# A change to a kernel

A Trainium2 kernel in Tile for eight cores. Each change is traced through the code before it is run; then its result is given, and at the end why.

## The inputs

From the reference program:

~~~python
kernel_name = 'mk_flamingo_gated_d1_seqx_r8_37eb9a'
~~~

The reference program's inputs, by name, type and shape, before any split over the cores:

~~~text
x: bfloat16 [8, 100, 128]
ctx_512: bfloat16 [8, 1444, 64]
g_xattn: bfloat16 [1]
g_ffn: bfloat16 [1]
L0_xattn_Wq: bfloat16 [128, 1024]
L0_xattn_Wk: bfloat16 [64, 1024]
L0_xattn_Wv: bfloat16 [64, 1024]
L0_xattn_Wo: bfloat16 [1024, 128]
L0_xattn_bo: bfloat16 [128]
L0_ffn_w_gate: bfloat16 [352, 128]
L0_ffn_w_up: bfloat16 [352, 128]
L0_ffn_w_down: bfloat16 [128, 352]
~~~

## The kernel

This version passes the check below. Lines that stand in the diff are not repeated here, as marked.

~~~python
# ... lines 1 to 299 stand in the diff
~~~

## The check

Each version is built for the chip and then run in the instruction-level simulator with its race detector on. The run must end, and the outputs must be finite and agree with the reference within bounds. A version can fail by a data race, a semaphore race, a deadlock, NaN or inf, wrong values, a read of memory that it has not written, or a refusal by the build. The simulator fills memory that was never written with NaN and refuses most reads of bytes that still belong to an earlier tile. Tile gives a tile its slot at its first write; tiles of one tag take their slots in the order in which the code first writes them, while other ready work may be reordered; a deadlock over slots is found when the kernel is built.

## Change 1, to the kernel above

~~~diff
--- before.py
+++ after.py
@@ -1,299 +1,407 @@
+import math
 from concourse import bass, mybir
 from concourse.masks import make_identity
 F32 = mybir.dt.float32
 BF16 = mybir.dt.bfloat16
 F16 = mybir.dt.float16
 I32 = mybir.dt.int32
-U16 = mybir.dt.uint16
 ALU = mybir.AluOpType
 ACT = mybir.ActivationFunctionType
 AX = mybir.AxisListType
+ET = mybir.EngineType
 NB, N, D = 8, 100, 128
 M, C = 1444, 64
 MT, MR = 11, 36
 IF = 352
+IS = IF // 8
+ALL = ("core_a", "core_b", "hbm")
 def input_shard_spec():
     return {
-        "x": (("core_a", "core_b", "hbm"), None, None),
-        "ctx_512": (("core_a", "core_b", "hbm"), None, None),
+        "x": (ALL, None, None),
+        "ctx_512": (ALL, None, None),
+        "L0_ffn_w_gate": (ALL, None),
+        "L0_ffn_w_up": (ALL, None),
     }
+def b3(ap):
+    return ap.rearrange("p (b k) -> p b k", k=16)
 def kernel(tc, ins, outs):
     nc = tc.nc
     out = outs[0]
     x, ctx = ins["x"], ins["ctx_512"]
-    def quant(pool, src_ap, rows, nblk, dst_ap, name, tie, rstd=None):
-        w = nblk * 16
-        v3 = lambda ap: ap.rearrange("p (b k) -> p b k", k=16)
-        amax = pool.tile([128, nblk], F32, name=name + "_am")
-        nc.vector.tensor_reduce(out=amax[:rows], in_=v3(src_ap), axis=AX.X, op=ALU.max, apply_absolute_value=True)
-        sc = pool.tile([128, nblk], F32, name=name + "_sc")
-        if rstd is not None:
-            am2 = pool.tile([128, nblk], F32, name=name + "_am2")
-            nc.vector.tensor_scalar(out=am2[:rows], in0=amax[:rows], scalar1=rstd, scalar2=1.0 / 6.0, op0=ALU.mult, op1=ALU.mult)
-            nc.vector.tensor_scalar(out=sc[:rows], in0=am2[:rows], scalar1=1e-12, scalar2=None, op0=ALU.max)
-        else:
-            nc.vector.tensor_scalar(out=sc[:rows], in0=amax[:rows], scalar1=1.0 / 6.0, scalar2=1e-12, op0=ALU.mult, op1=ALU.max)
-        rs = pool.tile([128, nblk], F32, name=name + "_rs")
-        nc.vector.reciprocal(out=rs[:rows], in_=sc[:rows])
-        if tie:
-            nc.vector.tensor_scalar(out=rs[:rows], in0=rs[:rows], scalar1=1.0 - 2.0**-15, scalar2=None, op0=ALU.mult)
-        xn = pool.tile([128, w], F32, name=name + "_xn")
-        rb = rs[:rows].unsqueeze(2).to_broadcast([rows, nblk, 16])
-        if rstd is not None:
-            nc.vector.scalar_tensor_tensor(out=v3(xn[:rows]), in0=v3(src_ap), scalar=rstd, in1=rb, op0=ALU.mult, op1=ALU.mult)
-        else:
-            nc.vector.tensor_tensor(out=v3(xn[:rows]), in0=v3(src_ap), in1=rb, op=ALU.mult)
-        mg = pool.tile([128, w], BF16, name=name + "_mg")
-        ex = pool.tile([128, w], I32, name=name + "_ex")
-        nc.vector.tensor_scalar(out=ex[:rows], in0=xn[:rows].bitcast(I32), scalar1=0x7F800000, scalar2=None, op0=ALU.bitwise_and)
-        nc.vector.tensor_scalar(out=mg[:rows], in0=ex[:rows].bitcast(F32), scalar1=96.0, scalar2=96.0, op0=ALU.mult, op1=ALU.max)
-        t = pool.tile([128, w], BF16, name=name + "_t")
-        nc.vector.tensor_tensor(out=t[:rows], in0=xn[:rows], in1=mg[:rows], op=ALU.add)
-        q = pool.tile([128, w], BF16, name=name + "_q")
-        nc.vector.tensor_tensor(out=q[:rows], in0=t[:rows], in1=mg[:rows], op=ALU.subtract)
-        sb = sc[:rows].unsqueeze(2).to_broadcast([rows, nblk, 16])
-        nc.vector.tensor_tensor(out=v3(dst_ap), in0=v3(q[:rows]), in1=sb, op=ALU.mult)
+    V, S, G, T = nc.vector, nc.scalar, nc.gpsimd, nc.tensor
     with (
         tc.sbuf_pool(name="cst", bufs=1) as cp,
         tc.sbuf_pool(name="wrk", bufs=2) as wp,
-        tc.sbuf_pool(name="att", bufs=3) as ap_,
         tc.psum_pool(name="ps", bufs=1) as pp,
+        tc.manual_schedule(engines={ET.PE, ET.DVE, ET.Activation, ET.Pool, ET.SP}),
     ):
-        nc.scalar.preload_act_table_set("natural_log_exp_and_others")
-        x_sb = cp.tile([N, D], BF16, name="x_sb")
+        def sb(shape, dt, name):
+            return cp.tile(shape, dt, name=name)
+        def ms(shape, dt, name):
+            return pp.tile(shape, dt, name=name, tag="ms", bufs=2)
+        x_sb = sb([N, D], BF16, "x_sb")
+        ctx_c = sb([128, MT, C], BF16, "ctx_c")
+        wq = sb([128, 1024], BF16, "wq")
+        wk = sb([64, 1024], BF16, "wk")
+        wv = sb([64, 1024], BF16, "wv")
+        wo = sb([128, 8, D], BF16, "wo")
+        tl = sb([128, C + 1], BF16, "tl")
+        wgu = sb([2 * IS, D], BF16, "wgu")
+        wd = sb([128, IF], BF16, "wd")
+        gb = sb([128, 2], BF16, "gb")
+        bo = sb([N, D], BF16, "bo")
+        warm = sb([128, 512], BF16, "warm")
         nc.sync.dma_start(out=x_sb[:], in_=x[0])
-        ctx_c = cp.tile([128, MT, C], BF16, name="ctx_c")
-        nc.scalar.dma_start(out=ctx_c[:], in_=ctx[0, 0 : 128 * MT, :].rearrange("(p t) c -> p t c", t=MT))
-        wq_sb = cp.tile([128, 1024], BF16, name="wq_sb")
-        nc.sync.dma_start(out=wq_sb[:], in_=ins["L0_xattn_Wq"][:, :])
-        wkv_sb = cp.tile([128, 1024], BF16, name="wkv_sb")
-        nc.gpsimd.dma_start(out=wkv_sb[0:64, :], in_=ins["L0_xattn_Wk"][:, :])
-        nc.scalar.dma_start(out=wkv_sb[64:128, :], in_=ins["L0_xattn_Wv"][:, :])
-        tl = cp.tile([128, 2, C + 1], BF16, name="tl")
-        nc.vector.memset(tl[:], 0.0)
-        nc.vector.memset(tl[0:MR, 0, C : C + 1], 1.0)
-        nc.vector.memset(tl[64 : 64 + MR, 1, C : C + 1], 1.0)
-        nc.sync.dma_start(out=tl[0:MR, 0, 0:C], in_=ctx[0, 128 * MT : M, :])
-        nc.sync.dma_start(out=tl[64 : 64 + MR, 1, 0:C], in_=ctx[0, 128 * MT : M, :])
-        wo_sb = cp.tile([128, 8, D], BF16, name="wo_sb")
-        nc.sync.dma_start(out=wo_sb[:], in_=ins["L0_xattn_Wo"].rearrange("(p d) e -> d p e", d=128))
-        wgu = cp.tile([88, 2, 4, D], BF16, name="wgu")
-        nc.sync.dma_start(out=wgu[:, 0], in_=ins["L0_ffn_w_gate"].rearrange("(p t) k -> p t k", t=4))
-        nc.sync.dma_start(out=wgu[:, 1], in_=ins["L0_ffn_w_up"].rearrange("(p t) k -> p t k", t=4))
-        wd = cp.tile([128, IF], BF16, name="wd")
+        S.dma_start(out=wq[:, 0:256], in_=ins["L0_xattn_Wq"][:, 0:256])
+        V.memset(warm[:], 0.0)
+        V.memset(tl[:], 0.0)
+        V.memset(tl[0:MR, C : C + 1], 1.0)
+        V.memset(tl[64 : 64 + MR, C : C + 1], 1.0)
+        nc.sync.dma_start(out=ctx_c[:], in_=ctx[0, 0 : 128 * MT, :].rearrange("(p t) c -> p t c", t=MT))
+        S.dma_start(out=wk[:, :], in_=ins["L0_xattn_Wk"][:, :])
+        S.preload_act_table_set("natural_log_exp_and_others")
+        nc.sync.dma_start(out=wq[:, 256:1024], in_=ins["L0_xattn_Wq"][:, 256:1024])
+        nc.sync.dma_start(out=tl[0:MR, 0:C], in_=ctx[0, 128 * MT : M, :])
+        nc.sync.dma_start(out=tl[64 : 64 + MR, 0:C], in_=ctx[0, 128 * MT : M, :])
+        ident = sb([128, 128], BF16, "ident")
+        make_identity(nc, ident[:])
+        ident16 = sb([128, 128], F16, "ident16")
+        G.tensor_copy(out=ident16[:], in_=ident[:])
+        cst = sb([128, 3], F32, "cst")
+        G.memset(cst[:, 0:1], 1e-5)
+        G.memset(cst[:, 1:2], math.log(1e-12))
+        G.dma_start(out=wgu[0:IS], in_=ins["L0_ffn_w_gate"][:, :])
+        G.dma_start(out=wgu[IS : 2 * IS], in_=ins["L0_ffn_w_up"][:, :])
+        nc.sync.dma_start(out=wv[:], in_=ins["L0_xattn_Wv"][:, :])
+        nc.sync.dma_start(out=wo[:], in_=ins["L0_xattn_Wo"].rearrange("(p d) e -> d p e", d=128))
         nc.sync.dma_start(out=wd[:], in_=ins["L0_ffn_w_down"][:, :])
-        gb = cp.tile([128, 2], BF16, name="gb")
-        nc.gpsimd.dma_start(out=gb[:, 0:1], in_=ins["g_xattn"][:].partition_broadcast(128))
-        nc.gpsimd.dma_start(out=gb[:, 1:2], in_=ins["g_ffn"][:].partition_broadcast(128))
-        bo_b = cp.tile([N, D], BF16, name="bo_b")
-        nc.gpsimd.dma_start(out=bo_b[:], in_=ins["L0_xattn_bo"][:].partition_broadcast(N))
-        ident = cp.tile([128, 128], BF16, name="ident")
-        make_identity(nc, ident[:])
-        ident32 = cp.tile([128, 128], F32, name="ident32")
-        nc.gpsimd.tensor_copy(out=ident32[:], in_=ident[:])
-        ident16 = cp.tile([128, 128], F16, name="ident16")
-        nc.gpsimd.tensor_copy(out=ident16[:], in_=ident[:])
-        wk_bd = cp.tile([128, 8, 128], BF16, name="wk_bd")
-        nc.gpsimd.memset(wk_bd[:], 0.0)
-        wv_bd = cp.tile([128, 8, 128], BF16, name="wv_bd")
-        nc.gpsimd.memset(wv_bd[:], 0.0)
-        ctxT = cp.tile([128, MT + 1, 128], F16, name="ctxT")
-        nc.gpsimd.memset(ctxT[64:128], 0.0)
-        nc.gpsimd.memset(ctxT[0:64, MT, :], 0.0)
-        qt = cp.tile([128, 4, 400], F16, name="qt")
-        nc.gpsimd.memset(qt[64:128], 0.0)
-        ctxa = cp.tile([128, MT, C + 1], BF16, name="ctxa")
-        nc.gpsimd.memset(ctxa[:, :, C : C + 1], 1.0)
+        ctxT = sb([128, 7, 128], BF16, "ctxT")
+        G.memset(ctxT[64:128, 5:7, :], 0.0)
+        ctxa = sb([128, MT, C + 1], BF16, "ctxa")
+        G.memset(ctxa[:, :, C : C + 1], 1.0)
+        G.tensor_copy(out=ctxa[:, :, 0:C], in_=ctx_c[:])
+        NAT = 6
+        ats = [sb([128, 832], BF16, f"at{k}") for k in range(NAT)]
+        for k in range(NAT):
+            G.memset(ats[k][:, 600:832], 0.0)
+        G.dma_start(out=gb[:, 0:1], in_=ins["g_xattn"][:].partition_broadcast(128))
+        G.dma_start(out=gb[:, 1:2], in_=ins["g_ffn"][:].partition_broadcast(128))
+        G.dma_start(out=bo[:], in_=ins["L0_xattn_bo"][:].partition_broadcast(N))
+        wv_bd = sb([128, 8, 128], BF16, "wv_bd")
+        G.memset(wv_bd[:], 0.0)
+        ident32 = sb([128, 128], F32, "ident32")
+        G.tensor_copy(out=ident32[:], in_=ident[:])
+        wps = ms([128, 512], F32, "wps")
+        for _ in range(6):
+            T.matmul(wps[:], warm[:, 0:128], warm[:], start=True, stop=True)
         def ln_stats(src, name):
             st = wp.tile([N, 6], F32, name=name + "_st")
-            nc.vector.bn_stats(out=st[:], in_=src)
+            V.bn_stats(out=st[:], in_=src)
             mv = wp.tile([N, 2], F32, name=name + "_mv")
-            nc.vector.bn_aggr(out=mv[:], in_=st[:])
-            ve = wp.tile([N, 1], F32, name=name + "_ve")
-            nc.vector.tensor_scalar(out=ve[:], in0=mv[:, 1:2], scalar1=1e-5, scalar2=None, op0=ALU.add)
+            V.bn_aggr(out=mv[:], in_=st[:])
             ln = wp.tile([N, 1], F32, name=name + "_ln")
-            nc.scalar.activation(out=ln[:], in_=ve[:], func=ACT.Ln)
-            rstd = wp.tile([N, 1], F32, name=name + "_rs")
-            nc.scalar.activation(out=rstd[:], in_=ln[:], func=ACT.Exp, scale=-0.5)
-            return mv, rstd
-        mv1, rstd1 = ln_stats(x_sb[:], "l1")
-        xl = cp.tile([N, D], F16, name="xl")
-        nc.vector.tensor_scalar(out=xl[:], in0=x_sb[:], scalar1=mv1[:, 0:1], scalar2=rstd1[:], op0=ALU.subtract, op1=ALU.mult)
-        xlT_p = pp.tile([128, N], F16, name="xlT_p", tag="ms", bufs=1)
-        nc.tensor.transpose(xlT_p[:], xl[:], ident16[0:N, 0:N])
-        xlT = cp.tile([128, N], F16, name="xlT")
-        nc.scalar.copy(out=xlT[:], in_=xlT_p[:])
-        wqT = cp.tile([128, 8, 128], BF16, name="wqT")
-        mm = cp.tile([128, 8, 128], F16, name="mm")
-        wq_v = wq_sb[:].rearrange("p (q j e) -> p q j e", q=4, j=2)
-        wkv_v = wkv_sb[:].rearrange("p (q j e) -> p q j e", q=4, j=2)
-        def prep(q):
-            tp = pp.tile([128, 4, 128], BF16, name="tp", tag="pv", bufs=2)
+            S.activation(out=ln[:], in_=mv[:, 1:2], func=ACT.Ln, bias=cst[0:N, 0:1])
+            return mv, ln
+        mv1, ln1 = ln_stats(x_sb[:], "l1")
+        rstd1 = wp.tile([N, 1], F32, name="rstd1")
+        S.activation(out=rstd1[:], in_=ln1[:], func=ACT.Exp, scale=-0.5)
+        xl = sb([N, D], F16, "xl")
+        V.tensor_scalar(out=xl[:], in0=x_sb[:], scalar1=mv1[:, 0:1], scalar2=rstd1[:], op0=ALU.subtract, op1=ALU.mult)
+        wkT = sb([128, 8, 2, C], BF16, "wkT")
+        qt = sb([128, 4, 400], F16, "qt")
+        xlT = sb([128, N], F16, "xlT")
+        st = {}
+        def wk_tr(p0, p1):
+            t = ms([128, 8, C], BF16, "wktp")
+            for p in range(p0, p1):
+                T.transpose(t[:, p - p0, :], wk[:, 128 * p : 128 * p + 128], ident[0:64, 0:64])
+            st["wkt"] = t
+        def wk_ev(p0, p1, cpy):
+            n = p1 - p0
+            cpy(out=wkT[:, p0:p1], in_=st["wkt"][:, 0:n, :].unsqueeze(2).to_broadcast([128, n, 2, C]))
+        def q_mm(q):
+            t = ms([128, 2, N], F32, "qmp")
             for j in range(2):
-                nc.tensor.transpose(tp[:, j, :], wq_v[:, q, j], ident[:])
+                T.matmul(t[:, j, :], wq[:, 256 * q + 128 * j : 256 * q + 128 * j + 128], xlT[:], start=True, stop=True)
+            st["qmp"] = t
+        def q_ev(q, cpy):
+            qT = wp.tile([128, 2, N], F16, name="qT")
+            cpy(out=qT[:], in_=st["qmp"][:])
+            st["qT"] = qT
+        def qt_mm(q):
+            ab = [ms([128, 2, N], F32, "qpa"), ms([128, 2, N], F32, "qpb")]
             for j in range(2):
-                nc.tensor.transpose(tp[:, 2 + j, :], wkv_v[:, q, j], ident[:])
-            s = slice(2 * q, 2 * q + 2)
-            nc.vector.tensor_copy(out=wk_bd[0:64, s, 0:64], in_=tp[0:64, 2:4, 0:64])
-            nc.scalar.copy(out=wqT[:, s], in_=tp[:, 0:2])
-            nc.vector.tensor_copy(out=wk_bd[64:128, s, 64:128], in_=tp[64:128, 2:4, 0:64])
-            nc.vector.tensor_copy(out=wv_bd[0:64, s, 0:64], in_=tp[0:64, 2:4, 64:128])
-            nc.vector.tensor_copy(out=wv_bd[64:128, s, 64:128], in_=tp[64:128, 2:4, 64:128])
-            mp = pp.tile([128, 2, 128], F32, name="mp", tag="pv", bufs=2)
+                for r in range(2):
+                    sl = slice(64 * r, 64 * r + 64)
+                    T.matmul(
+                        ab[r][:, j, :], wkT[sl, 2 * q + j].rearrange("p two c -> p (two c)"), st["qT"][sl, j, :],
+                        start=True, stop=True,
+                    )
+            st["qp"] = ab
+        def qt_ev(q, cpys):
+            dst = qt[:, q, :].rearrange("p (j r n) -> p j r n", j=2, r=2)
+            for r in range(2):
+                cpys[r](out=dst[:, :, r, :], in_=st["qp"][r][:])
+        vcopy, scopy = V.tensor_copy, S.copy
+        wk_tr(0, 2)
+        cpp = pp.tile([128, 5, 128], BF16, name="cpp", tag="sc", bufs=2)
+        wk_ev(0, 2, scopy)
+        xlT_p = ms([128, N], F16, "xlT_p")
+        T.transpose(xlT_p[:], xl[:], ident16[0:N, 0:N])
+        vcopy(out=xlT[:], in_=xlT_p[:])
+        for g in range(5):
+            T.transpose(cpp[:, g, :], ctx_c[:, 2 * g : 2 * g + 2, :].rearrange("p t c -> p (t c)"), ident[:])
+        scopy(out=ctxT[:, 0:2, :], in_=cpp[:, 0:2, :])
+        q_mm(0)
+        q_ev(0, vcopy)
+        qt_mm(0)
+        qt_ev(0, (vcopy, scopy))
+        def ctx_rest():
+            c2 = pp.tile([128, 2, 128], BF16, name="c2", tag="sc", bufs=2)
+            T.transpose(c2[0:64, 0, :], ctx_c[:, 10, :], ident[:])
+            T.transpose(c2[0:64, 1, 0:MR], tl[0:MR, 0:C], ident[0:MR, 0:MR])
+            vcopy(out=ctxT[:, 2:5, :], in_=cpp[:, 2:5, :])
+            vcopy(out=ctxT[0:64, 5, :], in_=c2[0:64, 0, :])
+            vcopy(out=ctxT[64:128, 5, 0:MR], in_=c2[0:64, 1, 0:MR])
+            vcopy(out=ctxT[64:128, 6, 64 : 64 + MR], in_=c2[0:64, 1, 0:MR])
+        ctx_rest()
+        NG = 6
+        def score(i):
+            q, g = divmod(i, NG)
+            sc = pp.tile([128, 1024], F32, name="sc", tag="sc", bufs=2)
+            T.matmul(sc[:, 112:512], ctxT[0:64, g, :], qt[0:64, q, :], start=True, stop=True)
+            if g < 5:
+                w = 400
+                T.matmul(sc[:, 512:912], ctxT[64:128, g, :], qt[64:128, q, :], start=True, stop=True)
+            else:
+                w = 200
+                T.matmul(sc[:, 512:712], ctxT[64:128, 5, :], qt[64:128, q, 0:200], start=True, stop=False)
+                T.matmul(sc[:, 512:712], ctxT[64:128, 6, :], qt[64:128, q, 200:400], start=False, stop=True)
+            S.activation(out=ats[i % NAT][:, 0 : 400 + w], in_=sc[:, 112 : 512 + w], func=ACT.Exp, scale=0.125)
+        pv = {}
+        def pvmm(i):
+            q, g = divmod(i, NG)
+            at = ats[i % NAT]
+            if g == 0:
+                pv[q] = [pp.tile([128, 4, C + 1], F32, name=f"pv{r}", tag=f"pv{r}", bufs=1) for r in range(2)]
+            for u in range(2):
+                t = 2 * g + u
+                for h in range(4):
+                    for r in range(2):
+                        sl = slice(64 * r, 64 * r + 64)
+                        if t < MT:
+                            o = u * 400 + h * N
+                            rhs = ctxa[sl, t, :]
+                        else:
+                            if h // 2 != r:
+                                continue
+                            o = 400 + (h % 2) * N
+                            rhs = tl[sl, :]
+                        T.matmul(
+                            pv[q][r][:, h, :], at[sl, o : o + 128], rhs, start=t == 0 and h == 0, stop=t >= MT - 1,
+                            skip_group_check=True,
+                        )
+        xacc = [sb([N, D], F32, f"xacc{k}") for k in range(5)]
+        wvo = sb([128, 8, D], F32, "wvo")
+        tg = sb([128, 2], F32, "tg")
+        def fin_a(q):
+            sB = wp.tile([N, 4, C + 1], F32, name="sB")
+            vcopy(out=sB[:], in_=pv[q][1][0:N])
+            s = wp.tile([N, 4, C + 1], F32, name="s")
+            V.tensor_tensor(out=s[:], in0=pv[q][0][0:N], in1=sB[:], op=ALU.add)
+            rec = wp.tile([N, 4, 1], F32, name="rec")
+            V.reciprocal(out=rec[:], in_=s[:, :, C : C + 1])
+            on = wp.tile([N, 4, C], F32, name="on")
+            V.tensor_tensor(out=on[:], in0=s[:, :, 0:C], in1=rec[:].to_broadcast([N, 4, C]), op=ALU.mult)
+            st["on"] = on
+        def fin_b(q):
+            otp = ms([128, 2, N], F32, "otp")
             for j in range(2):
-                nc.tensor.matmul(mp[:, j, :], wqT[:, 2 * q + j, :], wk_bd[:, 2 * q + j, :], start=True, stop=True)
-            nc.vector.tensor_copy(
-                out=mm[:, s].rearrange("p j (two c) -> p two j c", two=2),
-                in_=mp[:].rearrange("p two (j c) -> p two j c", j=2),
-            )
-            qp = pp.tile([128, 2, N], F32, name="qp", tag="pv", bufs=2)
+                T.transpose(otp[:, j, :], st["on"][:, 2 * j : 2 * j + 2].rearrange("p h c -> p (h c)"), ident32[0:N, 0:N])
+            ot = wp.tile([128, 2, N], F32, name="ot")
+            vcopy(out=ot[:], in_=otp[:])
+            st["ot"] = ot
+        def fin_c(q):
+            acc = ms([N, D], F32, "acc")
             for j in range(2):
-                nc.tensor.matmul(qp[:, j, :], mm[:, 2 * q + j, :], xlT[:], start=True, stop=True)
-            nc.vector.tensor_copy(out=qt[:, q, 0:200], in_=qp[:].rearrange("p j n -> p (j n)"))
-            nc.scalar.copy(out=qt[0:64, q, 200:400], in_=qp[64:128].rearrange("p j n -> p (j n)"))
-        def ctx_prep(t0, t1):
-            cpp = pp.tile([64, 8, 128], BF16, name="cpp", tag="sc", bufs=2)
-            for t in range(t0, t1):
-                nc.tensor.transpose(cpp[:, t - t0, :], ctx_c[:, t, :], ident[:])
-            nc.scalar.copy(out=ctxT[0:64, t0:t1, :], in_=cpp[:, 0 : t1 - t0, :])
-        ctx_prep(0, 2)
-        prep(0)
-        ctx_prep(2, 8)
-        ctx_prep(8, MT)
-        nc.vector.tensor_copy(out=ctxa[:, :, 0:C], in_=ctx_c[:])
-        tlp = pp.tile([128, 2, 128], BF16, name="tlp", tag="ms", bufs=1)
-        nc.tensor.transpose(tlp[0:64, 0, 0:MR], tl[0:MR, 0, 0:C], ident[0:MR, 0:MR])
-        nc.vector.tensor_copy(out=ctxT[0:64, MT, 0:MR], in_=tlp[0:64, 0, 0:MR])
-        nc.vector.tensor_copy(out=ctxT[64:128, MT, 64 : 64 + MR], in_=tlp[0:64, 0, 0:MR])
-        acc = pp.tile([N, D], F32, name="acc", tag="acc", bufs=1)
-        wvo = cp.tile([128, 8, D], F32, name="wvo")
-        groups = [(0, 1), (2, 3), (4, 5), (6, 7), (8, 9), (10, 11)]
-        def score(q, g):
-            sc = pp.tile([128, 1024], F32, name="sc", tag="sc", bufs=2)
-            a, b = g
-            nc.tensor.matmul(sc[:, 112:512], ctxT[:, a, :], qt[:, q, :], start=True, stop=True)
-            w = 200 if b == MT else 400
-            nc.tensor.matmul(sc[:, 512 : 512 + w], ctxT[:, b, :], qt[:, q, 0:w], start=True, stop=True)
-            at = ap_.tile([128, 800], BF16, name="at", tag="at")
-            nc.scalar.activation(out=at[:, 0 : 400 + w], in_=sc[:, 112 : 512 + w], func=ACT.Exp, scale=0.125)
-            return at
-        def pvmm(pv, q, g, at):
-            for u, t in enumerate(g):
-                for h in range(4):
-                    first = t == 0 and h == 0
-                    if t < MT:
-                        lhs, rhs = at[:, u * 400 + h * N : u * 400 + h * N + N], ctxa[:, t, :]
-                    else:
-                        lhs, rhs = at[:, 400 + (h % 2) * N : 400 + (h % 2) * N + N], tl[:, h // 2, :]
-                    nc.tensor.matmul(pv[:, h, :], lhs, rhs, start=first, stop=t == MT, skip_group_check=True)
-        def finish(q, pv):
-            rec = wp.tile([N, 4, 1], F32, name="rec")
-            nc.vector.reciprocal(out=rec[:], in_=pv[:, :, C : C + 1])
-            on = wp.tile([N, 4, C], F32, name="on")
-            nc.vector.tensor_tensor(
-                out=on[:], in0=pv[:, :, 0:C], in1=rec[:].to_broadcast([N, 4, C]), op=ALU.mult
-            )
-            otp = pp.tile([128, 2, N], F32, name="otp", tag="ms", bufs=1)
-            for j in range(2):
-                nc.tensor.transpose(otp[:, j, :], on[:, 2 * j : 2 * j + 2].rearrange("p h c -> p (h c)"), ident32[0:N, 0:N])
-            ot = wp.tile([128, 2, N], F32, name="ot")
-            nc.vector.tensor_copy(out=ot[:], in_=otp[:])
-            for j in range(2):
-                nc.tensor.matmul(
-                    acc[:], ot[:, j, :], wvo[:, 2 * q + j, :], start=q == 0 and j == 0, stop=q == 3 and j == 1,
-                    skip_group_check=True,
-                )
-        def side(i):
-            if i in (0, 1, 2):
-                prep(i + 1)
-            if i == 3:
-                for hf in range(2):
-                    wvp = pp.tile([128, 4, D], F32, name="wvp", tag="ms", bufs=1)
-                    for k in range(4):
-                        p = 4 * hf + k
-                        nc.tensor.matmul(wvp[:, k, :], wv_bd[:, p, :], wo_sb[:, p, :], start=True, stop=True)
-                    nc.vector.tensor_copy(out=wvo[:, 4 * hf : 4 * hf + 4, :], in_=wvp[:])
-        seq = [(q, g) for q in range(4) for g in groups]
-        pvs = {}
-        prev = None
-        for i, (q, g) in enumerate(seq):
-            at = score(q, g)
-            side(i)
-            if g[0] == 0:
-                pvs[q] = pp.tile([N, 4, C + 1], F32, name="pv", tag="pv", bufs=2)
-            if prev is not None:
-                pq, pg, pat = prev
-                pvmm(pvs[pq], pq, pg, pat)
-                if pg[1] == MT:
-                    finish(pq, pvs[pq])
-            prev = (q, g, at)
-            if i == 5:
-                wguq = cp.tile([88, 2, 4, D], F16, name="wguq")
-                quant(cp, wgu[:].rearrange("p a t k -> p (a t k)"), 88, 64, wguq[:].rearrange("p a t k -> p (a t k)"), "wg", True)
-                wdq = cp.tile([128, IF], BF16, name="wdq")
-                quant(cp, wd[:], 128, 22, wdq[:], "wd", True)
-                tg = cp.tile([128, 2], F32, name="tg")
-                e2 = cp.tile([128, 2], F32, name="e2")
-                nc.scalar.activation(out=e2[:], in_=gb[:], func=ACT.Exp, scale=2.0)
-                nc.vector.tensor_scalar(out=e2[:], in0=e2[:], scalar1=1.0, scalar2=None, op0=ALU.add)
-                nc.vector.reciprocal(out=e2[:], in_=e2[:])
-                nc.vector.tensor_scalar(out=tg[:], in0=e2[:], scalar1=-2.0, scalar2=1.0, op0=ALU.mult, op1=ALU.add)
-                xb = cp.tile([N, D], F32, name="xb")
-                nc.vector.scalar_tensor_tensor(out=xb[:], in0=bo_b[:], scalar=tg[0:N, 0:1], in1=x_sb[:], op0=ALU.mult, op1=ALU.add)
-            if i == 14:
-                wguT = cp.tile([128, 2, 88, 4], F16, name="wguT")
-                for a in range(2):
-                    wtp = pp.tile([128, 4, 88], F16, name="wtp", tag="ms", bufs=1)
-                    for t in range(4):
-                        nc.tensor.transpose(wtp[:, t, :], wguq[:, a, t, :], ident16[0:88, 0:88])
-                    nc.vector.tensor_copy(out=wguT[:, a].rearrange("k p t -> k t p"), in_=wtp[:])
-                wdT = cp.tile([128, 3, 128], BF16, name="wdT")
-                wdp = pp.tile([128, 3, 128], BF16, name="wdp", tag="ms", bufs=1)
-                for k in range(3):
-                    w = min(128, IF - 128 * k)
-                    nc.tensor.transpose(wdp[0:w, k, :], wdq[:, 128 * k : 128 * k + w], ident[:])
-                nc.vector.tensor_copy(out=wdT[:, 0:2], in_=wdp[:, 0:2])
-                nc.vector.tensor_copy(out=wdT[0:96, 2], in_=wdp[0:96, 2])
-        pq, pg, pat = prev
-        pvmm(pvs[pq], pq, pg, pat)
-        finish(pq, pvs[pq])
-        x1 = cp.tile([N, D], F32, name="x1")
-        nc.vector.scalar_tensor_tensor(out=x1[:], in0=acc[:], scalar=tg[0:N, 0:1], in1=xb[:], op0=ALU.mult, op1=ALU.add)
-        mv2, rstd2 = ln_stats(x1[:], "l2")
-        xc = cp.tile([N, D], F32, name="xc")
-        nc.vector.tensor_scalar(out=xc[:], in0=x1[:], scalar1=mv2[:, 0:1], scalar2=None, op0=ALU.subtract)
-        xq = cp.tile([N, D], F16, name="xq")
-        quant(cp, xc[:], N, 8, xq[:], "xq", False, rstd=rstd2[:])
-        xqp = pp.tile([128, N], F16, name="xqp", tag="ms", bufs=1)
-        nc.tensor.transpose(xqp[:], xq[:], ident16[0:N, 0:N])
-        xqT = cp.tile([128, N], F16, name="xqT")
-        nc.vector.tensor_copy(out=xqT[:], in_=xqp[:])
-        gp = pp.tile([N, IF], F32, name="gp", tag="pv", bufs=2)
-        nc.tensor.matmul(gp[:], xqT[:], wguT[:, 0].rearrange("k p t -> k (p t)"), start=True, stop=True)
-        up = pp.tile([N, IF], F32, name="up", tag="pv", bufs=2)
-        nc.tensor.matmul(up[:], xqT[:], wguT[:, 1].rearrange("k p t -> k (p t)"), start=True, stop=True)
-        sg = cp.tile([N, IF], F32, name="sg")
-        nc.scalar.activation(out=sg[:], in_=gp[:], func=ACT.Silu)
-        hh = cp.tile([N, IF], F32, name="hh")
-        nc.vector.tensor_tensor(out=hh[:], in0=sg[:], in1=up[:], op=ALU.mult)
-        hq = cp.tile([N, IF], BF16, name="hq")
-        quant(cp, hh[:], N, 22, hq[:], "hq", False)
-        hp = pp.tile([128, 3, N], BF16, name="hp", tag="ms", bufs=1)
-        for k in range(3):
-            w = min(128, IF - 128 * k)
-            nc.tensor.transpose(hp[0:w, k, :], hq[:, 128 * k : 128 * k + w], ident[0:N, 0:N])
-        hT = cp.tile([128, 3, N], BF16, name="hT")
-        nc.vector.tensor_copy(out=hT[:, 0:2], in_=hp[:, 0:2])
-        nc.scalar.copy(out=hT[0:96, 2], in_=hp[0:96, 2])
-        dp = pp.tile([N, D], F32, name="dp", tag="acc", bufs=1)
-        for k in range(3):
-            w = min(128, IF - 128 * k)
-            nc.tensor.matmul(dp[:], hT[0:w, k, :], wdT[0:w, k, :], start=k == 0, stop=k == 2)
-        mine = cp.tile([N, D], BF16, name="mine")
-        nc.vector.scalar_tensor_tensor(out=mine[:], in0=dp[:], scalar=tg[0:N, 1:2], in1=x1[:], op0=ALU.mult, op1=ALU.add)
-        every = cp.tile([N, NB, D], BF16, name="every")
-        with tc.collective(replica_groups=[list(range(8))], shared_outs=[every[:]], sems=1) as cc:
-            (recv,) = cc.sems
-            inc = cc.remote_dma_broadcast_einops(every[:], mine[:], remote_sem=recv, repeat="R p f -> S p R f")
-            cc.wait_inc(recv, inc, acquire=[every[:]])
+                T.matmul(acc[:], st["ot"][:, j, :], wvo[:, 2 * q + j, :], start=j == 0, stop=j == 1)
+            V.scalar_tensor_tensor(out=xacc[q + 1][:], in0=acc[:], scalar=tg[0:N, 0:1], in1=xacc[q][:], op0=ALU.mult, op1=ALU.add)
+        def wv_tr():
+            t = ms([128, 8, C], BF16, "wvtp")
+            for p in range(8):
+                T.transpose(t[:, p, :], wv[:, 128 * p : 128 * p + 128], ident[0:64, 0:64])
+            vcopy(out=wv_bd[0:64, :, 0:C], in_=t[0:64])
+            vcopy(out=wv_bd[64:128, :, C : 2 * C], in_=t[64:128])
+        def wvo_mm(hf):
+            t = ms([128, 4, D], F32, "wvp")
+            for k in range(4):
+                T.matmul(t[:, k, :], wv_bd[:, 4 * hf + k, :], wo[:, 4 * hf + k, :], start=True, stop=True)
+            vcopy(out=wvo[:, 4 * hf : 4 * hf + 4, :], in_=t[:])
+        def gates():
+            e2 = sb([128, 2], F32, "e2")
+            S.activation(out=e2[:], in_=gb[:], func=ACT.Exp, scale=2.0)
+            e3 = sb([128, 2], F32, "e3")
+            V.tensor_scalar(out=e3[:], in0=e2[:], scalar1=1.0, scalar2=None, op0=ALU.add)
+            e4 = sb([128, 2], F32, "e4")
+            V.reciprocal(out=e4[:], in_=e3[:])
+            V.tensor_scalar(out=tg[:], in0=e4[:], scalar1=-2.0, scalar2=1.0, op0=ALU.mult, op1=ALU.add)
+            V.scalar_tensor_tensor(out=xacc[0][:], in0=bo[:], scalar=tg[0:N, 0:1], in1=x_sb[:], op0=ALU.mult, op1=ALU.add)
+        def wquant(src, rows, nblk, dst, nm):
+            w = nblk * 16
+            am, sc, rs, rt = (sb([128, nblk], F32, nm + k) for k in ("am", "sc", "rs", "rt"))
+            xn = sb([128, w], F32, nm + "xn")
+            ex = sb([128, w], I32, nm + "ex")
+            mg, t, qq = (sb([128, w], BF16, nm + k) for k in ("mg", "t", "q"))
+            R = slice(0, rows)
+            yield V.tensor_reduce(out=am[R], in_=b3(src), axis=AX.X, op=ALU.max, apply_absolute_value=True)
+            yield V.tensor_scalar(out=sc[R], in0=am[R], scalar1=1.0 / 6.0, scalar2=1e-12, op0=ALU.mult, op1=ALU.max)
+            yield V.reciprocal(out=rs[R], in_=sc[R])
+            yield V.tensor_scalar(out=rt[R], in0=rs[R], scalar1=1.0 - 2.0**-15, scalar2=None, op0=ALU.mult)
+            yield G.tensor_tensor(out=b3(xn[R]), in0=b3(src), in1=rt[R].unsqueeze(2).to_broadcast([rows, nblk, 16]), op=ALU.mult)
+            yield V.tensor_scalar(out=ex[R], in0=xn[R].bitcast(I32), scalar1=0x7F800000, scalar2=None, op0=ALU.bitwise_and)
+            yield V.tensor_scalar(out=mg[R], in0=ex[R].bitcast(F32), scalar1=96.0, scalar2=96.0, op0=ALU.mult, op1=ALU.max)
+            yield V.tensor_tensor(out=t[R], in0=xn[R], in1=mg[R], op=ALU.add)
+            yield V.tensor_tensor(out=qq[R], in0=t[R], in1=mg[R], op=ALU.subtract)
+            yield G.tensor_tensor(out=b3(dst), in0=b3(qq[R]), in1=sc[R].unsqueeze(2).to_broadcast([rows, nblk, 16]), op=ALU.mult)
+        wguq = sb([2 * IS, D], F16, "wguq")
+        wdq = sb([128, IF], BF16, "wdq")
+        wguT = sb([128, 2 * IS], F16, "wguT")
+        wall = sb([128, NB, 2 * IS], F16, "wall")
+        wdT = sb([128, 4, D], BF16, "wdT")
+        qg = wquant(wgu[:], 2 * IS, 8, wguq[:], "wg")
+        qd = wquant(wd[:], 128, 22, wdq[:], "wd")
+        CH = [(0, 96), (96, 96), (192, 80), (272, 80)]
+        def wgu_tr():
+            t = ms([128, 2 * IS], F16, "wgtp")
+            T.transpose(t[:], wguq[:], ident16[0 : 2 * IS, 0 : 2 * IS])
+            vcopy(out=wguT[:], in_=t[:])
+        def wd_tr():
+            t = ms([128, 4, D], BF16, "wdtp")
+            for k, (o, w) in enumerate(CH):
+                T.transpose(t[0:w, k, :], wdq[:, o : o + w], ident[:])
+            vcopy(out=wdT[0:96, 0:2], in_=t[0:96, 0:2])
+            vcopy(out=wdT[0:80, 2:4], in_=t[0:80, 2:4])
+        mine = sb([N, D], BF16, "mine")
+        every = sb([N, NB, D], BF16, "every")
+        with tc.collective(replica_groups=[list(range(8))], shared_outs=[wall[:], every[:]], sems=2) as cc:
+            s_w, s_o = cc.sems
+            inc = {}
+            def wsend():
+                inc["w"] = cc.remote_dma_broadcast_einops(wall[:], wguT[:], remote_sem=s_w, repeat="R p f -> S p R f")
+                cc.wait_inc(s_w, inc["w"], acquire=[wall[:]])
+            tasks = {}
+            def at_it(i, *fs):
+                tasks.setdefault(i, []).extend(fs)
+            at_it(0, lambda: wk_tr(2, 8))
+            at_it(1, lambda: wk_ev(2, 8, vcopy), lambda: q_mm(1), lambda: q_ev(1, vcopy))
+            at_it(2, lambda: qt_mm(1), lambda: qt_ev(1, (vcopy, vcopy)))
+            for q in (2, 3):
+                at_it(6 * q - 8, lambda q=q: q_mm(q), lambda q=q: q_ev(q, vcopy))
+                at_it(6 * q - 6, lambda q=q: qt_mm(q), lambda q=q: qt_ev(q, (vcopy, vcopy)))
+            at_it(3, gates)
+            at_it(4, wv_tr)
+            at_it(5, lambda: wvo_mm(0))
+            at_it(6, lambda: wvo_mm(1))
+            for k in range(10):
+                at_it(3 + k, lambda: next(qg), lambda: next(qd))
+            at_it(14, wgu_tr, wsend)
+            at_it(16, wd_tr)
+            pend = []
+            NI = 4 * NG
+            finq = {}
+            def run_fin(i):
+                for fn in finq.pop(i, []):
+                    fn()
+            i = 0
+            while i < NI or pend or finq:
+                if i < NI:
+                    score(i)
+                    pend.append(i)
+                n = 0
+                while pend and n < 2:
+                    k = pend[0]
+                    lag = 3 if k % NG == 0 and k else 1
+                    if i < k + lag:
+                        break
+                    pvmm(pend.pop(0))
+                    n += 1
+                    if k % NG == NG - 1:
+                        q = k // NG
+                        fin_a(q)
+                        d = 2 if q < 3 else 0
+                        finq.setdefault(i + d, []).append(lambda q=q: fin_b(q))
+                        finq.setdefault(i + 2 * d, []).append(lambda q=q: fin_c(q))
+                run_fin(i)
+                for f in tasks.pop(i, []):
+                    f()
+                i += 1
+            x1 = xacc[4]
+            mv2, ln2 = ln_stats(x1[:], "l2")
+            c12 = wp.tile([N, 1], F32, name="c12")
+            S.activation(out=c12[:], in_=ln2[:], func=ACT.Exp, scale=0.5, bias=cst[0:N, 1:2])
+            rstd2 = wp.tile([N, 1], F32, name="rstd2")
+            S.activation(out=rstd2[:], in_=ln2[:], func=ACT.Exp, scale=-0.5)
+            S.preload_act_table_set("silu_and_others")
+            def aquant(src, nblk, dst, nm, clamp, rstd):
+                w = nblk * 16
+                am, sc, rs = (sb([N, nblk], F32, nm + k) for k in ("am", "sc", "rs"))
+                xn = sb([N, w], F32, nm + "xn")
+                ex = sb([N, w], I32, nm + "ex")
+                mg, t, qq = (sb([N, w], BF16, nm + k) for k in ("mg", "t", "q"))
+                bc = lambda a: a.unsqueeze(2).to_broadcast([N, nblk, 16])
+                yield V.tensor_reduce(out=am[:], in_=b3(src), axis=AX.X, op=ALU.max, apply_absolute_value=True)
+                yield V.tensor_scalar(out=sc[:], in0=am[:], scalar1=1.0 / 6.0, scalar2=clamp, op0=ALU.mult, op1=ALU.max)
+                yield V.reciprocal(out=rs[:], in_=sc[:])
+                yield V.tensor_tensor(out=b3(xn[:]), in0=b3(src), in1=bc(rs[:]), op=ALU.mult)
+                s2 = sc
+                if rstd is not None:
+                    s2 = sb([N, nblk], F32, nm + "s2")
+                    V.tensor_scalar(out=s2[:], in0=sc[:], scalar1=rstd, scalar2=None, op0=ALU.mult)
+                yield V.tensor_scalar(out=ex[:], in0=xn[:].bitcast(I32), scalar1=0x7F800000, scalar2=None, op0=ALU.bitwise_and)
+                yield V.tensor_scalar(out=mg[:], in0=ex[:].bitcast(F32), scalar1=96.0, scalar2=96.0, op0=ALU.mult, op1=ALU.max)
+                yield V.tensor_tensor(out=t[:], in0=xn[:], in1=mg[:], op=ALU.add)
+                yield V.tensor_tensor(out=qq[:], in0=t[:], in1=mg[:], op=ALU.subtract)
+                yield V.tensor_tensor(out=b3(dst), in0=b3(qq[:]), in1=bc(s2[:]), op=ALU.mult)
+            xc = sb([N, D], F32, "xc")
+            V.tensor_scalar(out=xc[:], in0=x1[:], scalar1=mv2[:, 0:1], scalar2=None, op0=ALU.subtract)
+            xq = sb([N, D], F16, "xq")
+            for _ in aquant(xc[:], 8, xq[:], "xq", c12[:], rstd2[:]):
+                pass
+            xqp = ms([128, N], F16, "xqp")
+            T.transpose(xqp[:], xq[:], ident16[0:N, 0:N])
+            xqT = sb([128, N], F16, "xqT")
+            vcopy(out=xqT[:], in_=xqp[:])
+            HV = [(0, 192), (192, 160)]
+            hq = sb([N, IF], BF16, "hq")
+            hT = sb([128, 4, N], BF16, "hT")
+            hh = sb([N, IF], F32, "hh")
+            sg = sb([N, IF], F32, "sg")
+            wgv = wall[:, :, 0:IS]
+            wuv = wall[:, :, IS : 2 * IS]
+            def rcols(v, k):
+                return v[:, 4 * k : 4 * k + 4, :]
+            gpa = [pp.tile([N, 4, IS], F32, name=f"gp{k}", tag=f"pv{k}", bufs=1) for k in range(2)]
+            upa = [ms([N, 4, IS], F32, f"up{k}") for k in range(2)]
+            for k in range(2):
+                T.matmul(gpa[k][:], xqT[:], rcols(wgv, k), start=True, stop=True)
+                T.matmul(upa[k][:], xqT[:], rcols(wuv, k), start=True, stop=True)
+            for k in range(2):
+                o = slice(176 * k, 176 * k + 176)
+                S.activation(out=sg[:, o], in_=gpa[k][:].rearrange("p r j -> p (r j)"), func=ACT.Silu)
+                V.tensor_tensor(out=hh[:, o], in0=sg[:, o], in1=upa[k][:].rearrange("p r j -> p (r j)"), op=ALU.mult)
+            gens = [aquant(hh[:, o : o + w], w // 16, hq[:, o : o + w], f"h{k}", 1e-12, None) for k, (o, w) in enumerate(HV)]
+            for _ in range(9):
+                for gen in gens:
+                    next(gen)
+            hp = [pp.tile([128, 2, N], BF16, name=f"hp{k}", tag="sc", bufs=2) for k in range(2)]
+            for k, (o, w) in enumerate(CH):
+                T.transpose(hp[k // 2][0:w, k % 2, :], hq[:, o : o + w], ident[0:N, 0:N])
+            vcopy(out=hT[0:96, 0:2], in_=hp[0][0:96])
+            scopy(out=hT[0:80, 2:4], in_=hp[1][0:80])
+            dp = ms([N, D], F32, "dp")
+            for k, (o, w) in enumerate(CH):
+                T.matmul(dp[:], hT[0:w, k, :], wdT[0:w, k, :], start=k == 0, stop=k == 3)
+            V.scalar_tensor_tensor(out=mine[:], in0=dp[:], scalar=tg[0:N, 1:2], in1=x1[:], op0=ALU.mult, op1=ALU.add)
+            inc["o"] = cc.remote_dma_broadcast_einops(every[:], mine[:], remote_sem=s_o, repeat="R p f -> S p R f")
+            cc.wait_inc(s_o, inc["o"], acquire=[every[:]])
         nc.sync.dma_start(out=out.rearrange("r p f -> p r f"), in_=every[:])
~~~

### Trace

1. The hunks, in order.
   - Header and shard spec: `w_gate` and `w_up` become row-sharded (44 rows per core). `quant` is removed.
   - Pools: `cst` bufs=1, `wrk` bufs=2, and `ps` with tags `ms` (2), `sc` (2), `pv0`/`pv1` (1 each). Five engines go under `manual_schedule`. `sb()` makes `cst` tiles by `name`.
   - Loads, warm matmuls, LN with `cst` biases.
   - Query path: `wkT`, `qT`, `qpa`/`qpb`, `qt`. Context: `ctxT` with 7 blocks, two per 128 rows.
   - Scores and PV in K=64 row halves, six `ats`, per-q finish `fin_a`/`fin_b`/`fin_c` into `xacc`.
   - Generators `wquant` and `aquant`, a weight broadcast into `wall`, a task table, the FFN tail in chunks, and two semaphores.

2. PSUM: `sc` is [128,1024] F32, so 2 banks × 2 = 4. `ms` has at most 2 KiB per tile × 2 = 2 banks. `pv0` and `pv1` hold 4·65·4 = 1040 B each, 2 banks. The total is 8 of 8.

3. Do two row tiles write one bank? The Trainium skill's PSUM page says that different row tiles must not write one bank at the same time. `ab[r]` are separate tiles. `score` puts rows 0:64 in `sc[:, 112:512]` (bank 0) and rows 64:128 in `sc[:, 512:912]` (bank 1). For g=5 both second-bank matmuls use rows 64:128. `pv[q][r]` separates r. This is closed by tile choice.

4. `has_written` in `pv`: `start=t == 0 and h == 0` clears the bank once for each r. Heads 1 to 3 find clear bits and overwrite, then accumulate. `lhs` is 128 columns wide, so M=128 and all quadrants are covered. The extra rows 100..127 are never read, since `fin_a` takes `[0:N]`.

5. Is `at[sl, o : o + 128]` written everywhere? The maximum is o=700, ending at 828 of 832. The memset covers 600:832 and Exp writes 0:800. For g=5 Exp writes 0:600 and the last tail read is 500:628, covered by the memset of `ats[5]`, which only g=5 uses (24 scores, ring 6). Finite throughout.

6. Tail: `ctxT[64:128, 5, 0:36]` and `ctxT[64:128, 6, 64:100]` hold the 36 tail columns, and the rest is zero from the memset. Partitions 0..35 carry heads 0,1 and 64..99 carry heads 2,3. `h // 2 != r` selects accordingly, and `tl` is zero elsewhere. Right.

7. Loop by hand. i=0: score 0, then `wk_tr(2, 8)`. i=1: score 1, `pvmm(0)`, then `wk_ev`, `q_mm(1)`. i=2: `qt_mm(1)`, four trips before score 6. i=6: `pvmm(5)`, `fin_a(0)`, with `fin_b` at 8 and `fin_c` at 10. `k=6` has lag 3, so i=9 issues 6 and 7, while score 12 needs `ats[0]` only at i=12. `wvo` is filled at i=5 and 6, before 10. Last: i=24 issues `pvmm(23)`, and with d=0 `fin_a`, `fin_b`, `fin_c` all run there. No value is used before it is made.

8. `ms` rotation: no `ms` tile is held while two more are first written ahead of its reader. `qt_mm` takes two, then `qt_ev` reads both. `wktp` from i=0 is read first thing at i=1. `cpp` and `c2` fill the two `sc` slots and are read in `ctx_rest` before score 0. No cycle here.

9. Engine legality: each VectorE tensor op has at most one PSUM input (`sB` is copied first; `sg` is in SBUF). GpSimd touches SBUF only. Transposes keep the dtype with a matching identity. Matmuls such as `wq` BF16 with `xlT` F16 mix 2-byte dtypes; the Trainium skill does not say this is refused.

10. Generators: `wquant` has 10 yields and gets 10 `next` calls at i=3..12, before `wgu_tr` at 14 and `wd_tr` at 16. `aquant` has 9 yields and 9 trips. Counts agree.

11. Names in the `cst` pool, since `sb` passes only `name=name` and the pool has bufs=1. Do any two live tiles have one name? `wquant` builds `nm + k` for `"am", "sc", "rs", "rt"`, `"xn"`, `"ex"`, and `"mg", "t", "q"`. With nm `"wg"`: `wgmg`, `wgt`, `wgq`; the destination is `wguq`, distinct. With nm `"wd"`: `wdmg`, `wdt`, and `"wd" + "q"` = `wdq`. The destination is `wdq = sb([128, IF], BF16, "wdq")`. Both are [128, 352] BF16 with the same name. `aquant` gives `xqq`, `xqt`, `h0q`, `h1q` beside `xq`, `xqT`, `hq`, `hT`; all distinct. The removed `quant` used `name + "_q"`, giving `wd_q`, which kept them apart.

12. Does one name mean one slot? In this kernel a tile without an explicit tag takes its tag from its name, and tiles of one tag share `bufs` slots; here that is 1. The loop tiles `rec`, `on`, `ot` in `wrk` rely on the same sharing. So `qq` and the destination `wdq` share a single slot.

13. Follow it. At i=11 the ninth `next(qd)` writes `qq`: `V.tensor_tensor(out=qq[R], ...)`, so `qq` takes the `wdq` slot at its first write. At i=12 the tenth issues `G.tensor_tensor(out=b3(dst), in0=b3(qq[R]), ...)`. Its output, the destination, is first written here and needs the slot. The slot is freed only after the last reader of `qq`, which is this same instruction. It waits on its own completion.

14. Remaining places: `wall` is [128, 8, 88], and `rcols` gives 4·44 = 176 columns in rank order, matching the row shards. `s_w` and `s_o` are separate with one wait each. The c12 clamp times rstd2 restores the 1e-12 floor. The Silu table load follows the last Exp. Nothing worse is found.

15. Weighing: bank sharing, the ring of `ats` and the collective close. The name clash on `wdq` in a one-slot pool leaves an instruction needing a slot that its own input holds, on every schedule, and slots are resolved at build. The forecast is a slot deadlock found when the kernel is built; the remaining doubt is whether a repeated name shares the tag.

Verdict before the run: it deadlocks (chance of passing: 9 in 100).

### Result

The version deadlocked.

~~~text
concourse.bass_interp.DeadlockException: Deadlock detected!
Tile wdq_230 (needed by I-621, InstTensorTensor from kernel.py::265) is waiting for a slot of tag 'wdq' (without tag= or offset=, a tile's tag is its name) of pool 'cst' (bufs=1); all of that tag's slots are held by wdq_352.
If the tiles on a line above must be live at the same time, raise bufs= for their tag or give some of them another tag.
Core 0, ins I-638, InstRemoteDMABroadcastHostgenTriggerAnt from kernel.py::290 deadlocked waiting for instruction I-621, InstTensorTensor from kernel.py::265 to start in instruction I-638
Core 0, ins I-639, InstRemoteWaitInc from kernel.py::291 deadlocked waiting for instruction I-638, InstRemoteDMABroadcastHostgenTriggerAnt from kernel.py::290 to complete in instruction I-639
Core 0, ins I-719, InstMatmult from kernel.py::281 deadlocked waiting for instruction I-621, InstTensorTensor from kernel.py::265 to complete in instruction I-719
Core 0, ins I-720, InstMatmult from kernel.py::281 deadlocked waiting for instruction I-621, InstTensorTensor from kernel.py::265 to complete in instruction I-720
Core 0, ins I-720, InstMatmult from kernel.py::281 deadlocked waiting for instruction I-719, InstMatmult from kernel.py::281 to start in instruction I-720
Core 0, ins I-721, InstMatmult from kernel.py::281 deadlocked waiting for instruction I-720, InstMatmult from kernel.py::281 to start in instruction I-721
Core 0, ins I-722, InstMatmult from kernel.py::281 de
~~~

## Trying a fix

Steps 11 to 13 found this fault. wdq_230 is the destination, needed by I-621, the tenth `next(qd)` on GpSimd; wdq_352 is `qq`, holding the one slot of tag 'wdq' that I-621 reads. The scratch needs its own name; both must be live.

~~~diff
--- before.py
+++ after.py
@@ -252,5 +252,5 @@
             xn = sb([128, w], F32, nm + "xn")
             ex = sb([128, w], I32, nm + "ex")
-            mg, t, qq = (sb([128, w], BF16, nm + k) for k in ("mg", "t", "q"))
+            mg, t, qq = (sb([128, w], BF16, nm + k) for k in ("mg", "t", "qq"))
             R = slice(0, rows)
             yield V.tensor_reduce(out=am[R], in_=b3(src), axis=AX.X, op=ALU.max, apply_absolute_value=True)
~~~

The scratch tiles become `wgqq` and `wdqq`, names no other tile in `cst` has, so the last step of `wquant` finds a free slot for `wdq`. One more [128, 352] BF16 slot costs 704 bytes per partition, small beside the SBUF. The waits on I-621 by I-638 and I-719 go with it. The remaining risk is a fault the early stop hid: the collective with its two broadcasts, or the values against the bounds. Chance of passing: 82 in 100.

The patched version passed the check.

The patched version passed, so the name clash was the only fault that the check met in this change: the collective with its two broadcasts and the values, which the forecast left open, stayed within it. It was not run on a chip. The patch cures the fault and adds no order; it gives up only one more slot of 704 bytes per partition. The scratch names in `aquant` clash with nothing and need no mending.

## Why change 1 failed

The deciding rule stands in the message: without `tag=` or `offset=` a tile's tag is its name, and tiles of one tag share its `bufs` slots. Creation order does not help, because a slot is given at the first write. Before the change the scratch was named by `name + "_q"`, so it was `wd_q` beside the destination `wdq`, and each had its own slot.

On a chip. The build stops while the instructions are being ordered, so no program exists and nothing reaches a chip.

The trace in hindsight. The forecast was right. Step 11 decided it by spelling out the scratch name against the destination name, and steps 12 and 13 turned that into a slot deadlock. The recounts agree: 10 yields in `wquant` against 10 `next` calls at i=3 to 12, 9 in `aquant`, and 8 PSUM banks. The result settles the doubt left in step 15, whether a repeated name shares the tag: it does. Step 9 left the mixed BF16 and F16 matmul operands open; the patched version keeps them and passes the check.

To carry over. When a helper builds tile names by joining a prefix and a suffix, list every resulting name against the other names in the same pool. Tiles that share a name, with no `tag=` or `offset=`, may share slots as long as no more than `bufs` of them must be live at once. Where their tag has one slot (bufs=1), an instruction that reads one such tile and makes the first write of another waits for itself.
